# Gathering target rows and residual rows straight from the input tensors, with their own fetch schedule and semaphores, in place of a combined DRAM table

A Trainium2 kernel in raw Bass, reviewed for correctness before it was run.

## The reference

~~~python
import numpy as np
import jax
import jax.numpy as jnp
def _softmax(x, axis=-1):
    return jax.nn.softmax(x, axis=axis)
def _gelu(x):
    return jax.nn.gelu(x, approximate=True)
def _silu(x):
    return jax.nn.silu(x)
def _sigmoid(x):
    return jax.nn.sigmoid(x)
def _layernorm(x, axis=-1, eps=1e-05):
    m = jnp.mean(x, axis=axis, keepdims=True)
    v = jnp.var(x, axis=axis, keepdims=True)
    return (x - m) / jnp.sqrt(v + eps)
def _scatter_add(tgt, idx, src, axis=0):
    return tgt.at[idx].add(src)
def _segment_sum(src, seg, n):
    return jax.ops.segment_sum(src, seg, n)
kernel_name = 'mk_adj_resnorm_d1_adj_r2_8d99d3'
def setup_inputs(seed: int=0):
    np.random.seed(seed)
    _w = jnp.asarray
    def _rec_inputs():
        import jax
        import jax.numpy as jnp
        _gk = jax.random.key(seed)
        x = -0.0005207 + 1.001 * jax.random.normal(jax.random.fold_in(_gk, 1), (2048, 256), jnp.float32)
        _a = jax.random.bernoulli(jax.random.fold_in(_gk, 2), 0.00195312, (2048, 2048))
        adj = _a.astype(jnp.int32)
        _nm = jnp.ones((2048,), dtype=bool)
        nodemask = jnp.where(_nm, 1.0, 0.0).astype(jnp.int32)
        return (x, adj, nodemask)
    x, adj, nodemask = _rec_inputs()
    def _L0_gnn_setup():
        import jax, jax.numpy as jnp
        import numpy as np
        D = 256
        H = 8
        HD = D // H
        EPS = 1e-05
        NEG = -1e+30
        def layer_norm(x, scale, bias):
            mu = jnp.mean(x, axis=-1, keepdims=True)
            var = jnp.mean(jnp.square(x - mu), axis=-1, keepdims=True)
            return (x - mu) * jax.lax.rsqrt(var + EPS) * scale + bias
        key = jax.random.key(seed)
        ks = jax.random.split(key, 16)
        S = T = 2048
        inp = {'h_source': jax.random.normal(ks[0], (S, D), jnp.float32), 'h_target': jax.random.normal(ks[1], (T, D), jnp.float32), 'edge_mask': jax.random.randint(ks[2], (T, S), 0, 2, jnp.int32), 'source_mask': jnp.ones((S,), jnp.int32), 'target_mask': jnp.ones((T,), jnp.int32), 'ln1_scale': jnp.ones((D,), jnp.float32), 'ln1_bias': jnp.zeros((D,), jnp.float32), 'Wq': jax.random.normal(ks[3], (D, D), jnp.float32) / np.sqrt(D), 'bq': jnp.zeros((D,), jnp.float32), 'Wk': jax.random.normal(ks[4], (D, D), jnp.float32) / np.sqrt(D), 'bk': jnp.zeros((D,), jnp.float32), 'Wv': jax.random.normal(ks[5], (D, D), jnp.float32) / np.sqrt(D), 'bv': jnp.zeros((D,), jnp.float32), 'Wo': jax.random.normal(ks[6], (D, D), jnp.float32) / np.sqrt(D), 'bo': jnp.zeros((D,), jnp.float32), 'ln2_scale': jnp.ones((D,), jnp.float32), 'ln2_bias': jnp.zeros((D,), jnp.float32), 'W1': jax.random.normal(ks[7], (D, 4 * D), jnp.float32) / np.sqrt(D), 'W2': jax.random.normal(ks[8], (4 * D, D), jnp.float32) / np.sqrt(4 * D)}
        return inp
    _L0_gnn_all = _L0_gnn_setup()
    _L0_gnn_in = {k: v for k, v in _L0_gnn_all.items() if k in ('h_target', 'ln1_scale', 'ln1_bias', 'Wq', 'bq', 'Wk', 'bk', 'Wv', 'bv', 'Wo', 'bo', 'ln2_scale', 'ln2_bias', 'W1', 'W2')}
    del _L0_gnn_all
    return {'x': x, 'adj': adj, 'nodemask': nodemask, 'L0_gnn_h_target': _L0_gnn_in['h_target'], 'L0_gnn_ln1_scale': _L0_gnn_in['ln1_scale'], 'L0_gnn_ln1_bias': _L0_gnn_in['ln1_bias'], 'L0_gnn_Wq': _L0_gnn_in['Wq'], 'L0_gnn_bq': _L0_gnn_in['bq'], 'L0_gnn_Wk': _L0_gnn_in['Wk'], 'L0_gnn_bk': _L0_gnn_in['bk'], 'L0_gnn_Wv': _L0_gnn_in['Wv'], 'L0_gnn_bv': _L0_gnn_in['bv'], 'L0_gnn_Wo': _L0_gnn_in['Wo'], 'L0_gnn_bo': _L0_gnn_in['bo'], 'L0_gnn_ln2_scale': _L0_gnn_in['ln2_scale'], 'L0_gnn_ln2_bias': _L0_gnn_in['ln2_bias'], 'L0_gnn_W1': _L0_gnn_in['W1'], 'L0_gnn_W2': _L0_gnn_in['W2']}
def reference(x, adj, nodemask, L0_gnn_h_target, L0_gnn_ln1_scale, L0_gnn_ln1_bias, L0_gnn_Wq, L0_gnn_bq, L0_gnn_Wk, L0_gnn_bk, L0_gnn_Wv, L0_gnn_bv, L0_gnn_Wo, L0_gnn_bo, L0_gnn_ln2_scale, L0_gnn_ln2_bias, L0_gnn_W1, L0_gnn_W2):
    import jax
    import jax.numpy as jnp
    def _L0_gnn_ref(h_source, h_target, edge_mask, source_mask, target_mask, ln1_scale, ln1_bias, Wq, bq, Wk, bk, Wv, bv, Wo, bo, ln2_scale, ln2_bias, W1, W2):
        import jax, jax.numpy as jnp
        import numpy as np
        D = 256
        H = 8
        HD = D // H
        EPS = 1e-05
        NEG = -1e+30
        def layer_norm(x, scale, bias):
            mu = jnp.mean(x, axis=-1, keepdims=True)
            var = jnp.mean(jnp.square(x - mu), axis=-1, keepdims=True)
            return (x - mu) * jax.lax.rsqrt(var + EPS) * scale + bias
        smask = (source_mask == 1)[:, None]
        tmask = (target_mask == 1)[:, None]
        hs = layer_norm(h_source, ln1_scale, ln1_bias)
        ht = layer_norm(h_target, ln1_scale, ln1_bias)
        hs = jnp.where(smask, hs, 0.0)
        ht = jnp.where(tmask, ht, 0.0)
        T, S = (ht.shape[0], hs.shape[0])
        q = (ht @ Wq + bq).reshape(T, H, HD) / jnp.sqrt(jnp.float32(HD))
        k = (hs @ Wk + bk).reshape(S, H, HD)
        v = (hs @ Wv + bv).reshape(S, H, HD)
        logits = jnp.einsum('thd,shd->hts', q, k)
        logits = jnp.where(edge_mask[None] != 0, logits, NEG)
        probs = jax.nn.softmax(logits, axis=-1)
        ctx = jnp.einsum('hts,shd->thd', probs, v).reshape(T, D)
        attn = ctx @ Wo + bo
        attn = jnp.where(tmask, attn, 0.0)
        ht = ht + attn
        ht = layer_norm(ht, ln2_scale, ln2_bias)
        ht = jnp.where(tmask, ht, 0.0)
        ff = jax.nn.gelu(ht @ W1) @ W2
        return ht + ff
    x = _layernorm(x + _L0_gnn_ref(x, L0_gnn_h_target, adj, nodemask, nodemask, L0_gnn_ln1_scale, L0_gnn_ln1_bias, L0_gnn_Wq, L0_gnn_bq, L0_gnn_Wk, L0_gnn_bk, L0_gnn_Wv, L0_gnn_bv, L0_gnn_Wo, L0_gnn_bo, L0_gnn_ln2_scale, L0_gnn_ln2_bias, L0_gnn_W1, L0_gnn_W2), axis=-1)
    return x
_drawn_inputs = setup_inputs
def setup_inputs(seed=0):
    import zlib
    import numpy as np
    out = dict(_drawn_inputs(seed))
    spreads = {'L0_gnn_ln1_scale': (1.0, 0.2),
     'L0_gnn_ln1_bias': (0.0, 0.1),
     'L0_gnn_bq': (0.0, 0.415),
     'L0_gnn_bk': (0.0, 0.8),
     'L0_gnn_bv': (0.0, 0.1),
     'L0_gnn_bo': (0.0, 0.1),
     'L0_gnn_ln2_scale': (1.0, 0.2),
     'L0_gnn_ln2_bias': (0.0, 0.1)}
    factors = {}
    for name, (base, spread) in spreads.items():
        noise = np.random.default_rng([zlib.crc32(name.encode()), seed]).standard_normal(out[name].shape)
        drawn = base * np.exp(spread * noise) if base else spread * noise
        out[name] = jnp.asarray(drawn.astype(out[name].dtype))
    for name, factor in factors.items():
        out[name] = (out[name] * factor).astype(out[name].dtype)
    return out
~~~

## The kernel before

This version passed the check below.

Parts that the change does not touch are left out, as marked.

~~~python
from contextlib import ExitStack
import concourse.bass as bass
from concourse import mybir
ALU = mybir.AluOpType
ACT = mybir.ActivationFunctionType
AX = mybir.AxisListType
F32 = mybir.dt.float32
F16 = mybir.dt.float16
BF16 = mybir.dt.bfloat16
I32 = mybir.dt.int32
U32 = mybir.dt.uint32
P = 128
EPS = 1e-5
NEG = -1e30
LOWEST = -3.0e38
HALF_EXPONENT = 1597463007.0
ds = bass.ds
def graph_attention(nc, x, adj, nodemask, h_target, ln1_scale, ln1_bias, Wq, bq, Wk, bk, Wv, bv, Wo, bo,
                    ln2_scale, ln2_bias, W1, W2, out):
    N, D = x.shape
    H = 8
    HD = D // H
    DF = W1.shape[1]
    TILES = N // P
    DK = D // P
    FK = DF // P
    CH = 512
    CT = CH // P
    CHUNKS = N // CH
    Q_SCALE = 1.0 / float(HD) ** 0.5
    KV = 2 * D
    TAB = 2 * D
    SLOTS = [16, 8, 7, 6, 5, 5, 5, 4, 4, 4, 3, 3, 3, 2, 2, 2]
    CLASSES = [9, 8, 7, 6, 5, 4, 3, 2]
    NCLS = len(CLASSES)
    ROOM = [P * sum(s >= d for s in SLOTS) for d in CLASSES]
    ORDER = list(range(TILES - 1, -1, -1))
    PICKS = 16
    EXT = 2 + PICKS
    COLS = sum(2 + s for s in SLOTS)
    col_of = [sum(2 + s for s in SLOTS[:i]) for i in range(TILES)]
    QUARTERS = 4
    QT = TILES // QUARTERS
    UB = 4
    CW = P // UB
    SEG = 128
    SEGS = N // SEG
    KEY = 4096
    STEEP = 1.0e7
    CELLS = QUARTERS * UB
    AR = 6
    ER = 8
    TR = 13
    CR = 3
    YR = 2
    SAVES = 3
    QR = 6
    OWN_RING = 8
    LEAD = 5
    PIECE = 5
    OWN_STEP = [-5, -4, -3, -2, -1, 0, 1, 1, 2, 3, 4, 4, 5, 6, 7, 8]
    OWN_AT = [0, 0, 3, 4, 10, 13, 18, 20, 29, 31, 39]
    ROWS_BY = [(6, 12), (12, 16), (20, 23), (27, 30), (33, 37), (39, 45), (46, 50), (54, 58), (62, 67), (67, 71), (72, 76), (78, 81), (81, 81), (81, 81), (81, 81), (81, 81), (81, 81)]
    STEP_EDGES = [
# ... lines 65 to 82 left out
    RING = 52
    RING_BEGIN = 16
    KV_SLOTS = TILES
    WARM = 32
    HALF = N // 2
    HPG = 4
    GROUPS = H // HPG
    LR = 4
    DENSE_UNITS = TILES * H
    STAT_COLS = TILES * 7
    ctx = ExitStack()
    with ctx:
        def sb(name, shape, dt=F32):
            return ctx.enter_context(nc.sbuf_tensor(name, shape, dt))
        def sem(name):
            return ctx.enter_context(nc.semaphore(name))
        kv_dram = nc.dram_tensor("kv_scratch", (N + 1, KV), F32).ap()
        q_dram = nc.dram_tensor("q_scratch", (N, D), F32).ap()
        tab_dram = nc.dram_tensor("tab_scratch", (N, TAB), F32).ap()
        ctx_dram = nc.dram_tensor("ctx_scratch", (N, D), F32).ap()
        ident = sb("ident", [P, P])
        minus_half = sb("minus_half", [P, 8])
        mean_ones = sb("mean_ones", [P, CW])
        code_weights = sb("code_weights", [P, CW], BF16)
        ones_bf = sb("ones_bf", [P, P], BF16)
        below = sb("below", [P, P], BF16)
        numbers = sb("numbers", [P, P], I32)
        minus_lo = sb("minus_lo", [P, CELLS])
        classes = sb("classes", [P, NCLS], I32)
        room = sb("room", [1, NCLS])
        target_number = sb("target_number", [P, CELLS], I32)
        node_natural = sb("node_natural", [P, TILES])
        node = sb("node", [P, TILES])
        node_target = sb("node_target", [P, QUARTERS, UB], I32)
        ln1_col = sb("ln1_col", [P, 2, DK])
        ln2_col = sb("ln2_col", [P, 2, DK])
        stats = sb("stats", [P, CHUNKS, CT, 6])
        moments = sb("moments", [P, CHUNKS, CT, 2])
# ... lines 121 to 242 left out
        bank = [ctx.enter_context(nc.psum_tensor(f"bank{i}", [P, CH], F32)) for i in range(4)]
        score = [ctx.enter_context(nc.psum_tensor(f"score{i}", [P, HALF], F32)) for i in range(2)]
        banks = [b[:, :] for b in bank] + [score[i][:, j * CH:(j + 1) * CH] for i in range(2) for j in range(2)]
        turn_ps, proj_ps, code_ps = banks[0:2], banks[2:4], banks[4:8]
        ctxt_ps, h2t_ps, attn_ps, ff_ps, hid_ps, own_ps = banks[0][:, 0:D], banks[0][:, D:KV], banks[1], banks[3], banks[4:6], banks[6:8]
        weights_ps = banks[2][:, 0:SLOTS[0] * H].rearrange("p (j h) -> p j h", h=H)
        class_ps, rank_ps, place_ps, mean_ps, tally_ps = banks[4], banks[5], banks[6], banks[0], banks[4]
        turned = bank[0:2]
        ctx_ps = bank[2]
        back_ps = bank[3]
        ln_loaded = sem("ln_loaded")
        wkv_loaded = sem("wkv_loaded")
        bkv_loaded = sem("bkv_loaded")
        wq_loaded = sem("wq_loaded")
        late_loaded = sem("late_loaded")
        bias_loaded = sem("bias_loaded")
        x_loaded = [sem(f"x_loaded{c}") for c in range(CHUNKS)]
        node_loaded = sem("node_loaded")
        adj_loaded = [sem(f"adj_loaded{r}") for r in range(AR)]
        rows_copied = sem("rows_copied")
        const_step = sem("const_step")
        ident_ready = sem("ident_ready")
        const_ready = sem("const_ready")
        natural_loaded = sem("natural_loaded")
        natural_ready = sem("natural_ready")
        node_ready = sem("node_ready")
        stat_step = sem("stat_step")
        var_ready = sem("var_ready")
        rstd_step = sem("rstd_step")
        rstd_ready = sem("rstd_ready")
        normed = sem("normed")
        h_turned = sem("h_turned")
        h_copied = sem("h_copied")
        projected = sem("projected")
        kv_read = sem("kv_read")
# ... lines 278 to 299 left out
        lo_split = sem("lo_split")
        lo_ready = sem("lo_ready")
        apart_step = sem("apart_step")
        lo_ready_late = sem("lo_ready_late")
        placed = sem("placed")
        places_ready = sem("places_ready")
        tally_ready = sem("tally_ready")
        tally_turned = sem("tally_turned")
        flag_ready = sem("flag_ready")
        def pieces_of(m):
            edge = SLOTS[ORDER[m]]
            parts = (edge + PIECE - 1) // PIECE
            return [(edge * k // parts, edge * (k + 1) // parts) for k in range(parts)]
        gathered = [[sem(f"gathered{m}_{a}") for a, _ in pieces_of(m)] for m in range(TILES)]
        own_gathered = [sem(f"own_gathered{r}") for r in range(OWN_RING)]
        rows_loaded = [sem(f"rows_loaded{r}") for r in range(OWN_RING)]
        score_step = sem("score_step")
        shifted = sem("shifted")
        exp_done = sem("exp_done")
        share_step = sem("share_step")
        weigh_step = sem("weigh_step")
        context_ready = sem("context_ready")
        ctxt_turned = sem("ctxt_turned")
        ctxt_copied = sem("ctxt_copied")
        attn_ready = sem("attn_ready")
        y_sum_ready = sem("y_sum_ready")
        stats_done = sem("stats_done")
        moments_done = sem("moments_done")
        centred = sem("centred")
        rstd_late_ready = sem("rstd_late_ready")
        newton_step = sem("newton_step")
# ... lines 331 to 366 left out
        N_LN = 2
        N_LATE = 5
        ENGINES = 5
        QK = N // CH
# ... lines 371 to 373 left out
        def is_last(t):
            return isinstance(t, int) and t == TILES - 1
        def read_flag(eng):
            eng.wait_ge(flag_ready, 1)
            return eng.value_load(dense_flag[0:1, 0:1], min_val=0, max_val=1)
        PER_LIST = 2 + UB + 1 + 3 * UB
        def edges_free(eng, t):
# ... lines 381 to 384 left out
        def own_of(n):
            return n if n < TILES else n + TILES
        def tab_of(n):
            return tab[:, own_of(n) % TR, :]
        ring_at, ring_free = [], []
        for m in range(TILES):
            need = SLOTS[ORDER[m]]
            begin = ring_at[-1] + SLOTS[ORDER[m - 1]] if m else RING_BEGIN
            if begin + need > RING:
                begin = 0
            over = [o for o in range(m) if ring_at[o] < begin + need and begin < ring_at[o] + SLOTS[ORDER[o]]]
            ring_at.append(begin)
            ring_free.append(max(over) + 1 if over else 0)
        KEYS, VALUES = 0, 1
        LEAD_KEYS, LEAD_VALUES = 3, 2
        def stretch_of(name):
            m = int(name[1:].rstrip("abcd"))
            letter = name[1:].lstrip("0123456789")
            a, b = pieces_of(m)["abcd".index(letter) if letter else 0]
            return KEYS if name[0] == "K" else VALUES, m, a, b
        def parts_of(step):
            return [[stretch_of(name) for name in part.split()] for part in STEP_EDGES[step]]
        edge_work = {step: [w for part in parts_of(step) for w in part] for step in range(TILES + 1)}
        for stage, first in ((KEYS, LEAD_KEYS), (VALUES, LEAD_VALUES)):
            assert [w[1:] for some in edge_work.values() for w in some if w[0] == stage] == [
                (m, a, b) for m in range(first, TILES) for a, b in pieces_of(m)]
        own_work = {step: [] for step in range(-LEAD, TILES + 1)}
        for m, step in enumerate(OWN_STEP):
            own_work[step].append(m)
        ROOT = "root"
        lead_fetches = [(0, -1), (0, 0), (0, 1), (1, -1), (ROOT, 0), (2, -1), (1, 0), (ROOT, 1), (1, 1), (3, -1), (ROOT, 2),
                        (2, 0), (2, 1), (4, -1), (ROOT, 3), (3, 0), (ROOT, "res"), (3, 1), (ROOT, 4), (3, 2)]
        rows_to_fetch = [row for row in lead_fetches if row[0] != ROOT]
        edge_rows_left = [(m, j) for m in range(TILES) for j in range(SLOTS[ORDER[m]]) if (m, j) not in rows_to_fetch]
        for k, row in enumerate(edge_rows_left):
            rows_to_fetch += [(LEAD + o, -1) for o, ahead in enumerate(OWN_AT) if ahead == k] + [row]
        def fetches_of(step):
            begin = ROWS_BY[step - 1][1] if step else 0
            lead_rows = len(rows_to_fetch) - len(edge_rows_left) - len(OWN_AT)
            some = rows_to_fetch[lead_rows:]
            return some[begin:ROWS_BY[step][0]], some[ROWS_BY[step][0]:ROWS_BY[step][1]]
        stat_groups, group_at, column_of = [], {}, {}
        def add_group(key, some):
            begin = len(column_of)
            for row in some:
                column_of[row] = len(column_of)
            if some:
                group_at[key] = len(stat_groups)
                stat_groups.append((begin, len(column_of)))
        for lo in (0, TILES):
            if lo:
                for o in range(TILES, 2 * TILES):
                    add_group(("own", o), [("own", o)])
            else:
                for some in (0, 1, 2, 3, "res", 4):
                    add_group(("lead", some), [("res", 0) if some == "res" else ("own", some)])
            for step in range(0 if lo == 0 else -LEAD, TILES + 1):
                some = [("own", own_of(lo + m)) for m in own_work[step]]
                if 0 <= step + 1 < TILES:
                    some.append(("res", lo + step + 1))
                if step > 0:
                    some.append(("y", lo + step - 1))
                add_group((lo, step), some)
        group_of = {row: g for g, (a, b) in enumerate(stat_groups) for row, c in column_of.items() if a <= c < b}
        assert len(column_of) == STAT_COLS
        def on_pool(key):
            return key[0] != "own"
        def powers_until(key):
            return sum(group_at[other] <= group_at[key] for other in group_at if on_pool(other))
        def edge_rows(m):
            return kv_ring[:, ring_at[m]:ring_at[m] + SLOTS[ORDER[m]], :]
        def y_stays(n):
            return TILES - TR <= n < TILES
        def y_at(n):
            return tab[:, n % TR, 0:D] if y_stays(n) else y_out[:, n % YR, :]
        def node_of(n):
            if n >= TILES:
                return node_natural[:, n - TILES:n - TILES + 1]
            at = col_of[ORDER[n]] + 1
            return place_value[:, at:at + 1]
        def save_kv(eng, t):
            eng.wait_ge(kv_read, t + 2)
# ... lines 467 to 470 left out
        def _(sp):
# ... lines 472 to 477 left out
            load_x(0)
            for w, a in enumerate((ln1_scale, ln1_bias)):
                sp.dma_start(ln1_col[:, w, :], a.rearrange("(k p) -> p k", p=P),
                             allow_slow_non_contiguous=True).then_inc(ln_loaded, 16)
            sp.dma_start(node_target[:, :, :], nodemask.rearrange("(q u b) -> u q b", q=QUARTERS, b=UB),
                         allow_slow_non_contiguous=True).then_inc(node_loaded, 16)
            load_x(1)
            load_adj(0)
            load_adj(1)
            load_adj(2)
            load_x(2)
            load_adj(3)
            load_x(3)
            for dst, a in ((bqo[:, 0:D], bq), (bqo[:, D:KV], bo)):
                sp.dma_start(dst, a.rearrange("(a n) -> a n", a=1)).then_inc(bias_loaded, 16)
            for t in range(4, 9):
                load_adj(t)
            for t in range(9, 12):
                load_adj(t)
            for t in range(12, TILES):
                load_adj(t)
            sp.dma_start(wq_sb[:, :, :], Wq.rearrange("(k p) n -> p k n", p=P)).then_inc(wq_loaded, 16)
            for t in range(0, TILES - 6, 2):
                save_kv(sp, t)
            for w, a in enumerate((h_target, x)):
                sp.dma_start(tab_dram[:, w * D:(w + 1) * D], a[:, :]).then_inc(rows_copied, 16)
            for w, a in enumerate((ln2_scale, ln2_bias)):
                sp.dma_start(ln2_col[:, w, :], a.rearrange("(k p) -> p k", p=P),
                             allow_slow_non_contiguous=True).then_inc(late_loaded, 16)
            wait_marked(sp, TILES - 1)
            sp.wait_ge(own_gathered[0], 16)
            for dst, a in ((wo_sb, Wo), (w1_sb, W1), (w2_sb, W2)):
                sp.dma_start(dst[:, :, :], a.rearrange("(k p) n -> p k n", p=P)).then_inc(late_loaded, 16)
            sp.wait_ge(late_loaded, 16 * N_LATE)
            sp.sem_inc(late_done, 1)
            flag = read_flag(sp)
            with sp.If(flag == 0):
                sp.sem_inc(path_done, 1)
            with sp.Else():
                sp.wait_ge(late_done, ENGINES)
                sp.dma_start(node_target[:, :, :].rearrange("p q b -> p (q b)"), nodemask.rearrange("(t p) -> p t", p=P),
                             allow_slow_non_contiguous=True).then_inc(natural_loaded, 16)
                kv_all = kv_dram[1:N + 1, :].rearrange("(t p) n -> p t n", p=P)
                sp.dma_start(k_rows, kv_all[:, :, 0:D]).then_inc(rows_ready, 16)
                sp.dma_start(v_all, kv_all[:, :, D:KV]).then_inc(rows_ready, 16)
                sp.dma_start(adj_tile, adj[0:P, :]).then_inc(adj_again, 16)
# ... lines 524 to 538 left out
                        for g in range(GROUPS):
                            wait_alone(sp, scores_ready, 2 * (t * H + HPG * (g + 1)))
                            load_q(t + 1, g)
                    wait_alone(sp, ctx_ready, GROUPS * (t + 1))
                    sp.dma_start(ctx_dram[ds(t * P, P), :], ctx_norm[:, :]).then_inc(ctx_saved, 16)
                with sp.Fori(0, TILES - 1) as t:
                    attend(t)
                attend(TILES - 1)
                sp.wait_ge(ctx_saved, 16 * TILES)
                sp.dma_start(ctx_rows, ctx_dram.rearrange("(t p) n -> p t n", p=P)).then_inc(ctx_rows_ready, 16)
                sp.sem_inc(path_done, 1)
            sp.wait_ge(path_done, ENGINES)
            for r in range(YR):
                sp.wait_ge(y_saved[r], 16 * (TILES // YR))
            sp.wait_ge(kv_saved, 16 * TILES // 2)
            sp.wait_ge(rows_copied, 32)
            sp.wait_ge(mean_saved, 16)
        @block.gpsimd
        def _(pool):
            pool.memset(ident[:, :], 0.0).then_inc(const_step, 1)
            pool.wait_ge(const_step, 1)
            pool.affine_select(out=ident[:, :], in_=ident[:, :], compare_op=ALU.not_equal, fill=1.0, base=0,
                               pattern=[[-1, P]], channel_multiplier=1).then_inc(const_step, 1)
            pool.wait_ge(const_step, 2)
            pool.memset(minus_half[:, :], -0.5).then_inc(ident_ready, 1)
            pool.wait_ge(ident_ready, 1)
            def rsqrt1(c):
                pool.wait_ge(var_ready, 2 * c + 2)
                pool.tensor_tensor(rstd[:, c, :], var_eps[:, c, :], minus_half[:, 0:CT], ALU.pow).then_inc(rstd_step, 1)
                pool.wait_ge(rstd_step, c + 1)
                pool.tensor_tensor(shift[:, c, :], minus_mean[:, c, :], rstd[:, c, :], ALU.mult).then_inc(rstd_ready, 1)
# ... lines 570 to 608 left out
            pool.memset(row_zero[:, :], 0.0).then_inc(const_step, 1)
            for k, places_of_class in enumerate(ROOM):
                pool.memset(room[:, k:k + 1], float(places_of_class)).then_inc(const_step, 1)
            pool.wait_ge(const_step, 13 + UB + NCLS)
# ... lines 613 to 616 left out
            pool.memset(bias_rows[:, :], 0.0).then_inc(bias_step, 1)
            pool.wait_ge(bias_loaded, 32)
            wait_listing(0)
            pool.tensor_scalar(bqo[:, 0:D], bqo[:, 0:D], Q_SCALE, None, ALU.mult).then_inc(bias_step, 1)
            for w in range(3):
                pool.wait_ge(bias_step, 2 + 3 * w)
                pool.tensor_copy(bias_part, bqo).then_inc(bias_step, 1)
                pool.wait_ge(bias_step, 3 + 3 * w)
                pool.tensor_tensor(bqo, bqo, bias_part, ALU.subtract).then_inc(bias_step, 1)
                pool.wait_ge(bias_step, 4 + 3 * w)
                pool.tensor_copy(bias_rows[32 * w:32 * w + 1, :], bias_part).then_inc(bias_step, 1)
            pool.wait_ge(bias_step, 11)
            pool.sem_inc(bias_ready, 1)
            def fetch(m, j):
                i = ORDER[m]
                col = col_of[i] + (0 if j < 0 else 2 + j)
                at = bass.IndirectOffsetOnAxis(ap=places[:, col:col + 1], axis=0)
                if j < 0:
                    if m >= OWN_RING:
                        pool.wait_ge(centred, group_of["own", m - OWN_RING] + 1)
                    if m == 0:
                        pool.wait_ge(rows_copied, 32)
                    if m >= TR:
                        pool.wait_ge(y_sum_ready, m - TR + 1)
                    pool.indirect_dma_start(tab[:, m % TR, :], None, tab_dram[:, :], at).then_inc(own_gathered[m % OWN_RING], 16)
                else:
                    if (m, j) == (0, 0):
                        pool.wait_ge(kv_saved, 16 * TILES // 2)
                        pool.wait_ge(mean_saved, 16)
                    if j == 0 and ring_at[m] == 0:
                        wait_marked(pool, TILES - 1)
                    if j == 0 and ring_free[m]:
                        pool.wait_ge(context_ready, ring_free[m])
                    piece = [k for k, (a, b) in enumerate(pieces_of(m)) if a <= j < b][0]
                    pool.indirect_dma_start(kv_ring[:, ring_at[m] + j, :], None, kv_dram[:, :], at).then_inc(
                        gathered[m][piece], 16)
            def fetch_dense(o):
                t, r = o % TILES, o % TR
                if o >= TILES + OWN_RING:
                    pool.wait_ge(shift_late_ready, group_of["own", o - OWN_RING] + 1)
                if o - TR < TILES:
                    pool.wait_ge(y_sum_ready, TILES)
                elif o - TR < 2 * TILES:
                    pool.wait_ge(own_turned, o - TR + 1)
                else:
                    pool.wait_ge(y_sum_ready, o - TR - TILES + 1)
                pool.dma_start(tab[:, r, :], tab_dram[t * P:(t + 1) * P, :]).then_inc(rows_loaded[o % OWN_RING], 16)
            def rsqrt_group(key):
                g = group_at[key]
                a, b = stat_groups[g]
                pool.wait_ge(centred, g + 1)
                pool.tensor_tensor(rstd_late[:, a:b], var_late[:, a:b], minus_half[:, 0:b - a], ALU.pow).then_inc(rstd_late_ready, 1)
            def save(n):
                pool.wait_ge(y_ready, n + 1)
                if n < TILES:
                    at = col_of[ORDER[n]]
                    pool.indirect_dma_start(out[:, :], bass.IndirectOffsetOnAxis(ap=places[:, at:at + 1], axis=0),
                                            y_at(n), None).then_inc(y_saved[n % YR], 16)
                else:
                    t = n - TILES
                    pool.dma_start(out[t * P:(t + 1) * P, :], y_at(n)).then_inc(y_saved[n % YR], 16)
            def finish(lo):
                hi = lo + TILES
                if lo == 0:
                    for m, j in lead_fetches:
                        if m == ROOT:
                            rsqrt_group(("lead", j))
                        else:
                            fetch(m, j)
                saved, drained = lo, False
                for s in range(lo if lo == 0 else lo - LEAD, hi + 1):
                    step = s - lo
                    if lo == 0:
                        for m, j in fetches_of(step)[0]:
                            fetch(m, j)
                    else:
                        for m in own_work[step]:
                            fetch_dense(own_of(lo + m))
                    if (lo, step) in group_at and on_pool((lo, step)):
                        rsqrt_group((lo, step))
                    if lo == 0:
                        for m, j in fetches_of(step)[1]:
                            fetch(m, j)
                    all_gathered = lo > 0 or ROWS_BY[step] == ROWS_BY[-1]
                    if lo == 0 and all_gathered and not drained:
                        pool.drain()
                        drained = True
                    upto = s if all_gathered or not y_stays(s - 1) else 0
                    for n in range(saved, upto if s == hi else min(upto, saved + SAVES)):
                        save(n)
                        saved = n + 1
# ... lines 708 to 723 left out
        def _(pe):
# ... lines 725 to 796 left out
            pe.wait_ge(classed, 1)
            pe.matmul(class_ps[:, 0:1], classes_flat, ones_bf[:, 0:1], start=True, stop=True).then_inc(class_summed, 1)
            pe.matmul(rank_ps[:, 0:P], below[:, :], classes_flat, start=True, stop=False)
            pe.wait_ge(class_spread, 1)
            pe.matmul(rank_ps[:, 0:P], class_total[:, :], below[:, :], start=False, stop=True).then_inc(rank_summed, 1)
            pe.wait_ge(spread_ready, NCLS)
            for g in (2, 0, 3, 1):
# ... lines 804 to 840 left out
            def project_out(n):
                if n == 0:
                    pe.wait_ge(late_loaded, 16 * N_LATE)
                if n > 0:
                    pe.wait_ge(h2_ready, n)
# ... lines 846 to 873 left out
            def mlp_out(n, half):
                pe.wait_ge(gelu_ready, 2 * n + half + 1)
                if half == 0 and n > 0:
                    pe.wait_ge(y_sum_ready, n)
                for f in range(FK // 2 * half, FK // 2 * (half + 1)):
                    pe.matmul(ff_ps[:, 0:D], gelu_t[:, n % 2, f, :], w2_sb[:, f, :], start=(f == 0), stop=False,
# ... lines 880 to 1040 left out
        def _(act):
# ... lines 1042 to 1126 left out
            def exponential(m):
                act.wait_ge(shifted, m + 1)
                part = logits[:, m % 3, 0:SLOTS[ORDER[m]], :]
                act.activation(part, part, ACT.Exp).then_inc(exp_done, 1)
            def exponentials(some):
                for stage, m, _, b in some:
                    if stage == KEYS and b == SLOTS[ORDER[m]]:
# ... lines 1134 to 1178 left out
            def copy_h2(n):
# ... lines 1180 to 1182 left out
                for k in range(DK):
                    act.activation(h2_t[:, n % 2, k, :], h2t_ps[:, k * P:(k + 1) * P], ACT.Identity,
                                   bias=ln2_col[:, 1, k:k + 1], scale=ln2_col[:, 0, k:k + 1]).then_inc(h2_copied, 1)
            def finish(lo):
                hi = lo + TILES
# ... lines 1188 to 1303 left out
        def _(dve):
            dve.wait_ge(ident_ready, 1)
            def unit_stats(c):
# ... lines 1307 to 1312 left out
                dve.wait_ge(stat_step, 2 * CT * c + 2 * CT)
                dve.tensor_scalar(var_eps[:, c, :], moments[:, c, :, 1], EPS, None, ALU.add).then_inc(var_ready, 1)
                dve.tensor_scalar(minus_mean[:, c, :], moments[:, c, :, 0], -1.0, None, ALU.mult).then_inc(var_ready, 1)
            def add_bias(t):
                dve.wait_ge(projected, t + 1)
# ... lines 1318 to 1325 left out
            def split_keys(q):
# ... lines 1327 to 1329 left out
                dve.wait_ge(pick_step, base + 1)
                dve.tensor_scalar(cand_source[:, :], cand_i[:, :], KEY - 1, None, ALU.bitwise_and).then_inc(pick_step, 1)
                for b in range(UB):
                    dve.tensor_scalar(bits[:, b, :], cand_i[:, :], KEY.bit_length() - 1 + b, 1, ALU.logical_shift_right,
# ... lines 1334 to 1400 left out
            dve.wait_ge(pick_step, listed)
            dve.tensor_scalar(found[:, last_quarter, :], ext[:, last_quarter, 2:EXT], 0.0, None, ALU.is_gt).then_inc(pick_step, 1)
            dve.wait_ge(pick_step, listed + 1)
            dve.tensor_reduce(tally[:, 1, last_quarter], found[:, last_quarter, :], AX.X, ALU.add).then_inc(pick_step, 1)
# ... lines 1405 to 1421 left out
            dve.wait_ge(pick_step, listed + 5)
            dve.tensor_scalar(rank_hi[:, :], rank_i[:, :], P.bit_length() - 1, None, ALU.logical_shift_right).then_inc(pick_step, 1)
            dve.tensor_scalar(rank_lo[:, :], rank_i[:, :], P - 1, None, ALU.bitwise_and).then_inc(lo_split, 1)
            dve.wait_ge(pick_step, listed + 6)
            dve.tensor_tensor(hi_hot[:, :, :],
# ... lines 1427 to 1450 left out
            dve.wait_ge(wq_loaded, 16)
            dve.tensor_scalar(wq_sb[:, :, :], wq_sb[:, :, :], Q_SCALE, None, ALU.mult).then_inc(node_ready, 1)
            dve.wait_ge(placed, 1)
            dve.tensor_scalar(places[:, :], place_ps[:, 0:COLS], float(N), None, ALU.min).then_inc(places_ready, 1)
            dve.tensor_scalar(place_mask[:, :], place_ps[:, 0:COLS], 0.0, NEG, ALU.is_equal, ALU.mult).then_inc(places_ready, 1)
            dve.tensor_copy(place_value[:, :], place_ps[:, 0:COLS]).then_inc(places_ready, 1)
# ... lines 1457 to 1462 left out
            def set_flag():
# ... lines 1464 to 1466 left out
                dve.wait_ge(pick_step, base + 2)
                dve.tensor_scalar(faults[:, 1:2], edge_total[:, :], float(N * N), None, ALU.not_equal).then_inc(pick_step, 1)
                dve.wait_ge(pick_step, base + 3)
                dve.tensor_reduce(dense_flag[:, :], faults[:, :], AX.X, ALU.max).then_inc(flag_ready, 1)
# ... lines 1471 to 1510 left out
            def weigh_values(m, a, b):
# ... lines 1512 to 1529 left out
                if a == 0 and b < edge:
                    return
                dve.wait_ge(weigh_step, weighed)
                before = edge_rows(m)[:, 0, D:KV]
                other = values[:, 1, :] if a == 0 else values[:, 0, :]
                if b < edge:
                    dve.tensor_tensor(before, before, other, ALU.add).then_inc(weigh_step, 1)
                    weighed += 1
                else:
                    if m >= CR:
                        dve.wait_ge(ctxt_turned, m - CR + 1)
                    dve.tensor_tensor(context[:, m % CR, :], before, other, ALU.add).then_inc(context_ready, 1)
            def weigh_edges(some):
                for stage, m, a, b in some:
                    if stage == KEYS:
                        weigh_keys(m, a, b)
                    else:
                        weigh_values(m, a, b)
            def add_x(n):
                dve.wait_ge(ff_ready, n + 1)
                if n >= 2:
                    dve.wait_ge(y_ready, n - 1)
                dve.scalar_tensor_tensor(out=y_sum[:, n % 2, :], in0=ff_ps[:, 0:D], scalar=node_of(n),
                                         in1=tab_of(n)[:, D:TAB], op0=ALU.mult, op1=ALU.add).then_inc(y_sum_ready, 1)
            def wait_own(o):
                if o < TILES:
                    dve.wait_ge(own_gathered[o % OWN_RING], 16 * (o // OWN_RING + 1))
                else:
                    dve.wait_ge(rows_loaded[o % OWN_RING], 16 * ((o - TILES) // OWN_RING + 1))
            stats_taken = 0
            def take_stats(key, own, n_res, n_y):
                nonlocal stats_taken
                g = group_at[key]
                a, b = stat_groups[g]
                begin = stats_taken
                rows = []
                for i, o in enumerate(own):
                    wait_own(o)
                    rows.append((stats_own[:, i, :], column_of["own", o]))
                    dve.bn_stats(stats_own[:, i, :], tab[:, o % TR, 0:D]).then_inc(stats_done, 1)
                if n_y is not None:
                    dve.wait_ge(y_sum_ready, n_y + 1)
                    rows.append((stats_late[:, 1, :], column_of["y", n_y]))
                    dve.bn_stats(stats_late[:, 1, :], y_sum[:, n_y % 2, :]).then_inc(stats_done, 1)
                if n_res is not None:
                    dve.wait_ge(attn_ready, n_res + 1)
                    rows.append((stats_late[:, 0, :], column_of["res", n_res]))
                    dve.bn_stats(stats_late[:, 0, :], attn_ps[:, 0:D]).then_inc(stats_done, 1)
                for i, (found_stats, column) in enumerate(rows):
                    dve.wait_ge(stats_done, begin + i + 1)
                    dve.bn_aggr(moments_late[:, column, :], found_stats).then_inc(moments_done, 1)
                stats_taken += len(rows)
                dve.wait_ge(moments_done, stats_taken)
                dve.tensor_scalar(var_late[:, a:b], moments_late[:, a:b, 1], EPS, None, ALU.add).then_inc(centred, 1)
            newton_steps = 0
            def newton(a, b):
                nonlocal newton_steps
                var, root, product = var_late[:, a:b], rstd_late[:, a:b], product_late[:, a:b]
                dve.tensor_scalar(root.bitcast(I32), var.bitcast(I32), -0.5, HALF_EXPONENT, ALU.mult, ALU.add).then_inc(newton_step, 1)
                newton_steps += 1
                for _ in range(3):
                    dve.wait_ge(newton_step, newton_steps)
                    dve.tensor_tensor(product, root, root, ALU.mult).then_inc(newton_step, 1)
                    dve.wait_ge(newton_step, newton_steps + 1)
                    dve.scalar_tensor_tensor(out=product, in0=product, scalar=-0.5, in1=var, op0=ALU.mult,
                                             op1=ALU.mult).then_inc(newton_step, 1)
                    dve.wait_ge(newton_step, newton_steps + 2)
                    dve.scalar_tensor_tensor(out=root, in0=product, scalar=1.5, in1=root, op0=ALU.add,
                                             op1=ALU.mult).then_inc(newton_step, 1)
                    newton_steps += 3
# ... lines 1600 to 1655 left out
            with dve.Else():
# ... lines 1657 to 1673 left out
                def negate(t, h):
                    dve.wait_ge(masked, 2 * (t * H + h) + 2)
                    dve.tensor_scalar(negmax[:, h:h + 1], rowmax[:, h, 1:2], -1.0, None, ALU.mult).then_inc(negmax_ready, 1)
                def copy_quarter(t, h, q, free):
                    u = t * H + h
# ... lines 1679 to 1736 left out
_INS = ["x", "adj", "nodemask", "L0_gnn_h_target", "L0_gnn_ln1_scale", "L0_gnn_ln1_bias", "L0_gnn_Wq", "L0_gnn_bq",
        "L0_gnn_Wk", "L0_gnn_bk", "L0_gnn_Wv", "L0_gnn_bv", "L0_gnn_Wo", "L0_gnn_bo", "L0_gnn_ln2_scale",
        "L0_gnn_ln2_bias", "L0_gnn_W1", "L0_gnn_W2"]
def kernel(**inputs):
# ... lines 1741 to 1746 left out
    for name in _INS:
        a = _np.ascontiguousarray(inputs[name])
        arrays[f"in_{name}_dram"] = a
        args.append(nc.dram_tensor(f"in_{name}_dram", a.shape, _mybir.dt.from_np(a.dtype), kind="ExternalInput").ap())
    shape = inputs["x"].shape
    args.append(nc.dram_tensor("out_0_dram", shape, _mybir.dt.float32, kind="ExternalOutput").ap())
# ... lines 1753 to 1756 left out
~~~

## The change

The change removes the scratch table that joined `h_target` and `x` in DRAM, along with the two copies that filled it. The pool queue now gathers the `h_target` half of each `tab` row directly, and gathers the `x` half later under a separate `x_gathered` ring, since only `add_x` needs it. `X_AT` places the residual gathers among the edge gathers, and `fetches_of` is rewritten so that `ROWS_BY` still counts only the other rows. The first gathers no longer wait for a DRAM-to-DRAM copy.

~~~diff
--- before.py
+++ after.py
@@ -97,9 +97,8 @@
         def sem(name):
             return ctx.enter_context(nc.semaphore(name))
         kv_dram = nc.dram_tensor("kv_scratch", (N + 1, KV), F32).ap()
         q_dram = nc.dram_tensor("q_scratch", (N, D), F32).ap()
-        tab_dram = nc.dram_tensor("tab_scratch", (N, TAB), F32).ap()
         ctx_dram = nc.dram_tensor("ctx_scratch", (N, D), F32).ap()
         ident = sb("ident", [P, P])
         minus_half = sb("minus_half", [P, 8])
         mean_ones = sb("mean_ones", [P, CW])
@@ -258,9 +257,8 @@
         bias_loaded = sem("bias_loaded")
         x_loaded = [sem(f"x_loaded{c}") for c in range(CHUNKS)]
         node_loaded = sem("node_loaded")
         adj_loaded = [sem(f"adj_loaded{r}") for r in range(AR)]
-        rows_copied = sem("rows_copied")
         const_step = sem("const_step")
         ident_ready = sem("ident_ready")
         const_ready = sem("const_ready")
         natural_loaded = sem("natural_loaded")
@@ -311,9 +309,9 @@
             parts = (edge + PIECE - 1) // PIECE
             return [(edge * k // parts, edge * (k + 1) // parts) for k in range(parts)]
         gathered = [[sem(f"gathered{m}_{a}") for a, _ in pieces_of(m)] for m in range(TILES)]
         own_gathered = [sem(f"own_gathered{r}") for r in range(OWN_RING)]
-        rows_loaded = [sem(f"rows_loaded{r}") for r in range(OWN_RING)]
+        x_gathered = [sem(f"x_gathered{r}") for r in range(OWN_RING)]
         score_step = sem("score_step")
         shifted = sem("shifted")
         exp_done = sem("exp_done")
         share_step = sem("share_step")
@@ -410,20 +408,25 @@
                 (m, a, b) for m in range(first, TILES) for a, b in pieces_of(m)]
         own_work = {step: [] for step in range(-LEAD, TILES + 1)}
         for m, step in enumerate(OWN_STEP):
             own_work[step].append(m)
-        ROOT = "root"
-        lead_fetches = [(0, -1), (0, 0), (0, 1), (1, -1), (ROOT, 0), (2, -1), (1, 0), (ROOT, 1), (1, 1), (3, -1), (ROOT, 2),
+        ROOT, RESIDUAL = "root", -2
+        X_AT = [0, 0, 3, 4, 10, 13, 18, 20, 29, 31, 39, 45, 52, 60, 68, 76]
+        lead_fetches = [(0, -1), (0, 0), (0, 1), (1, -1), (ROOT, 0), (1, 0), (2, -1), (ROOT, 1), (1, 1), (3, -1), (ROOT, 2),
                         (2, 0), (2, 1), (4, -1), (ROOT, 3), (3, 0), (ROOT, "res"), (3, 1), (ROOT, 4), (3, 2)]
         rows_to_fetch = [row for row in lead_fetches if row[0] != ROOT]
         edge_rows_left = [(m, j) for m in range(TILES) for j in range(SLOTS[ORDER[m]]) if (m, j) not in rows_to_fetch]
         for k, row in enumerate(edge_rows_left):
+            rows_to_fetch += [(m, RESIDUAL) for m, ahead in enumerate(X_AT) if ahead == k]
             rows_to_fetch += [(LEAD + o, -1) for o, ahead in enumerate(OWN_AT) if ahead == k] + [row]
         def fetches_of(step):
-            begin = ROWS_BY[step - 1][1] if step else 0
-            lead_rows = len(rows_to_fetch) - len(edge_rows_left) - len(OWN_AT)
+            lead_rows = len(rows_to_fetch) - len(edge_rows_left) - len(OWN_AT) - len(X_AT)
             some = rows_to_fetch[lead_rows:]
-            return some[begin:ROWS_BY[step][0]], some[ROWS_BY[step][0]:ROWS_BY[step][1]]
+            other = [k + 1 for k, row in enumerate(some) if row[1] != RESIDUAL]
+            def upto(count):
+                return other[count - 1] if count else 0
+            begin = upto(ROWS_BY[step - 1][1]) if step else 0
+            return some[begin:upto(ROWS_BY[step][0])], some[upto(ROWS_BY[step][0]):upto(ROWS_BY[step][1])]
         stat_groups, group_at, column_of = [], {}, {}
         def add_group(key, some):
             begin = len(column_of)
             for row in some:
@@ -495,18 +498,15 @@
             for t in range(9, 12):
                 load_adj(t)
             for t in range(12, TILES):
                 load_adj(t)
+            for w, a in enumerate((ln2_scale, ln2_bias)):
+                sp.dma_start(ln2_col[:, w, :], a.rearrange("(k p) -> p k", p=P),
+                             allow_slow_non_contiguous=True).then_inc(late_loaded, 16)
             sp.dma_start(wq_sb[:, :, :], Wq.rearrange("(k p) n -> p k n", p=P)).then_inc(wq_loaded, 16)
             for t in range(0, TILES - 6, 2):
                 save_kv(sp, t)
-            for w, a in enumerate((h_target, x)):
-                sp.dma_start(tab_dram[:, w * D:(w + 1) * D], a[:, :]).then_inc(rows_copied, 16)
-            for w, a in enumerate((ln2_scale, ln2_bias)):
-                sp.dma_start(ln2_col[:, w, :], a.rearrange("(k p) -> p k", p=P),
-                             allow_slow_non_contiguous=True).then_inc(late_loaded, 16)
             wait_marked(sp, TILES - 1)
-            sp.wait_ge(own_gathered[0], 16)
             for dst, a in ((wo_sb, Wo), (w1_sb, W1), (w2_sb, W2)):
                 sp.dma_start(dst[:, :, :], a.rearrange("(k p) n -> p k n", p=P)).then_inc(late_loaded, 16)
             sp.wait_ge(late_loaded, 16 * N_LATE)
             sp.sem_inc(late_done, 1)
@@ -550,9 +550,8 @@
             sp.wait_ge(path_done, ENGINES)
             for r in range(YR):
                 sp.wait_ge(y_saved[r], 16 * (TILES // YR))
             sp.wait_ge(kv_saved, 16 * TILES // 2)
-            sp.wait_ge(rows_copied, 32)
             sp.wait_ge(mean_saved, 16)
         @block.gpsimd
         def _(pool):
             pool.memset(ident[:, :], 0.0).then_inc(const_step, 1)
@@ -628,18 +627,22 @@
             pool.wait_ge(bias_step, 11)
             pool.sem_inc(bias_ready, 1)
             def fetch(m, j):
                 i = ORDER[m]
-                col = col_of[i] + (0 if j < 0 else 2 + j)
+                col = col_of[i] + (0 if j in (-1, RESIDUAL) else 2 + j)
                 at = bass.IndirectOffsetOnAxis(ap=places[:, col:col + 1], axis=0)
-                if j < 0:
+                if j == -1:
                     if m >= OWN_RING:
                         pool.wait_ge(centred, group_of["own", m - OWN_RING] + 1)
-                    if m == 0:
-                        pool.wait_ge(rows_copied, 32)
                     if m >= TR:
                         pool.wait_ge(y_sum_ready, m - TR + 1)
-                    pool.indirect_dma_start(tab[:, m % TR, :], None, tab_dram[:, :], at).then_inc(own_gathered[m % OWN_RING], 16)
+                    pool.indirect_dma_start(tab[:, m % TR, 0:D], None, h_target[:, :], at).then_inc(own_gathered[m % OWN_RING], 16)
+                elif j == RESIDUAL:
+                    if m >= OWN_RING:
+                        pool.wait_ge(y_sum_ready, m - OWN_RING + 1)
+                    if m >= TR:
+                        pool.wait_ge(y_sum_ready, m - TR + 1)
+                    pool.indirect_dma_start(tab[:, m % TR, D:TAB], None, x[:, :], at).then_inc(x_gathered[m % OWN_RING], 16)
                 else:
                     if (m, j) == (0, 0):
                         pool.wait_ge(kv_saved, 16 * TILES // 2)
                         pool.wait_ge(mean_saved, 16)
@@ -659,9 +662,10 @@
                 elif o - TR < 2 * TILES:
                     pool.wait_ge(own_turned, o - TR + 1)
                 else:
                     pool.wait_ge(y_sum_ready, o - TR - TILES + 1)
-                pool.dma_start(tab[:, r, :], tab_dram[t * P:(t + 1) * P, :]).then_inc(rows_loaded[o % OWN_RING], 16)
+                pool.dma_start(tab[:, r, 0:D], h_target[t * P:(t + 1) * P, :]).then_inc(own_gathered[o % OWN_RING], 16)
+                pool.dma_start(tab[:, r, D:TAB], x[t * P:(t + 1) * P, :]).then_inc(own_gathered[o % OWN_RING], 16)
             def rsqrt_group(key):
                 g = group_at[key]
                 a, b = stat_groups[g]
                 pool.wait_ge(centred, g + 1)
@@ -1546,17 +1550,20 @@
                     else:
                         weigh_values(m, a, b)
             def add_x(n):
                 dve.wait_ge(ff_ready, n + 1)
+                if n < TILES:
+                    dve.wait_ge(x_gathered[n % OWN_RING], 16 * (n // OWN_RING + 1))
                 if n >= 2:
                     dve.wait_ge(y_ready, n - 1)
                 dve.scalar_tensor_tensor(out=y_sum[:, n % 2, :], in0=ff_ps[:, 0:D], scalar=node_of(n),
                                          in1=tab_of(n)[:, D:TAB], op0=ALU.mult, op1=ALU.add).then_inc(y_sum_ready, 1)
             def wait_own(o):
                 if o < TILES:
                     dve.wait_ge(own_gathered[o % OWN_RING], 16 * (o // OWN_RING + 1))
                 else:
-                    dve.wait_ge(rows_loaded[o % OWN_RING], 16 * ((o - TILES) // OWN_RING + 1))
+                    dve.wait_ge(own_gathered[o % OWN_RING],
+                                16 * (TILES // OWN_RING) + 32 * ((o - TILES) // OWN_RING + 1))
             stats_taken = 0
             def take_stats(key, own, n_res, n_y):
                 nonlocal stats_taken
                 g = group_at[key]
~~~

## The check

The check is the build for the chip, then a run in the instruction-level simulator with its race detector on. The run must end, and the outputs must be finite and agree with the reference within bounds. The ways it can end:

A. it passes
B. a data race: two accesses to the same memory (SBUF, PSUM or DRAM) that nothing orders, a PSUM bank conflict among them
C. a semaphore race: a wait that different increments can meet, or an increment or clear that is not ordered with a wait and can change what the wait sees
D. deadlock or hang: instructions wait on each other for ever, whether the build finds the cycle, the simulator stops, or the run times out
E. NaN or inf turns up in an output or on the way
F. wrong values: finite, but they differ from the reference by more than the check allows
G. a read of memory that was never written or still holds another tile's data, or an access out of bounds
H. the build refuses the kernel: no space, an operand or instruction that the hardware rules do not allow, or a check of the builder such as low-precision accumulation
I. the chip stops the program with an error

## The review, before the run

**Fetch schedule (highest risk).** `SLOTS` sums to 79. `lead_fetches` has 20 entries, 6 of them `ROOT`. That leaves 14 rows: five own rows and nine edge rows, (0,0) to (3,2). So `edge_rows_left` holds 70 rows, and `k` runs from 0 to 69. `OWN_AT` adds 11, which gives the 81 that ends `ROWS_BY`.

`X_AT` has 16 entries and its last is 76. The test `if ahead == k` never holds for it, so `(15, RESIDUAL)` is never put in the list. Only 15 residual rows enter, yet the slice start subtracts 16:

- `rows_to_fetch` has 14 + 70 + 11 + 15 = 110 rows.
- `lead_rows` = 110 - 70 - 11 - 16 = 13, while the lead really has 14 rows.
- `some[0]` is therefore `(3, 2)`, the last lead row, which `lead_fetches` has just issued.

**First consequence: a repeated gather.** At step 0 the pool issues `fetch(3, 2)` again, straight after the first one. Both write `kv_ring[:, ring_at[3] + 2, :]`. For `j == 2` the branch contains no wait, so only their place in the queue separates the writes. The Trainium skill's DMA page (DMA: Bandwidth & Descriptors) says that DMAs on one queue are not ordered in their writes; only a wait on the completion semaphore orders them. The two writes are unordered.

`gathered[3][0]` now receives 64 where the three rows of that piece give 48. A consumer waiting for 48 can pass with any three of the four gathers done, so the repeated write is also unordered against the DVE's use of the slot.

**Second consequence: rows that never come.** `some` now holds 82 non-residual rows, and `upto(81)` stops before the last of them, `(15, 15)`. The last piece of `m = 15` is rows 12 to 15; its semaphore reaches 48 of 64. Separately, `add_x(15)` waits for `x_gathered[7]` at 32, but only `m = 7` increments it, to 16. The run cannot end even if the repeated gather is tolerated. No visible assert checks the length of the list against `X_AT`.

**What comes first.** The repeated gather happens at the start of step 0, and the missing rows matter only at the tail. An online race detector meets the write-write conflict first. A detector that treats one queue as FIFO would not report this write-write conflict, and one that reports only after the run would leave the hang as the result. The existing rings of eight semaphores, each with a wait before reuse, suggest that DMAs on one queue are treated as unordered.

**Checked and found safe:**
- `own_gathered` in the sparse path: `fetch(m, -1)` for `m >= 8` still waits on `centred` for `m - 8`, so each wait has one possible set of increments.
- `x_gathered` for `m >= 8` waits for `y_sum_ready` at `m - 7`, after `add_x(m - 8)` has consumed the earlier count.
- Slot reuse in `tab` modulo 13: both halves wait for `y_sum_ready` at `m - 12` when `m >= TR`. The two gathers write disjoint columns `0:D` and `D:TAB`.
- A retained `y` goes into `0:D` only, and `y_stays` gives distinct slots for 3 to 15.
- Dense path counts: 16 own gathers leave 32 on each semaphore, then two DMAs add 32 per row. `wait_own` uses that base and step.
- Shapes: `h_target` and `x` are (N, D) and use the same target index that `tab_dram` used, so the bounds are unchanged.
- Numerics are unchanged where the rows arrive.

**Less certain.** SP no longer waits for `own_gathered[0]` before loading `Wo`, `W1` and `W2`. `wait_marked(sp, TILES - 1)` remains. Whether those tiles share storage with later placement scratch is not visible. It looks like a pacing wait.

The least trustworthy place is `X_AT` ending in 76 together with `- len(X_AT)` in `lead_rows`.

A 1%, B 53%, C 9%, D 33%, E 0%, F 1%, G 1%, H 2%, I 0%.

Forecast: B

## The result

The version failed with a data race.

~~~text
RaceCondition: Single-core race (core 0)
WRITE(arena) without proper synchronization with prior op WRITE(arena) that updates gathered3_0 to 48, but this WRITE only waited on gathered3_0 >= 0. Both are SDMA packets (numbered per (queue, engine) ring, over the whole run, in the order their producers registered them): prior is packets on SWDGE queue 0 (qPoolDynamic) engines 0,1,2,3,4,5,6,7,8,9,10,11,12,13,14,15 (#13 on engine 0); current is packets on SWDGE queue 0 (qPoolDynamic) engines 0,1,2,3,4,5,6,7,8,9,10,11,12,13,14,15 (#14 on engine 0): same ring (engine 0), but no packet from #13 up to (not including) #14 carries DMB or WB, and  [cut]
Prior Instruction I-406 :  PL DMACopy out=[dt.float32@arena_set+12288:[[26624, 128], [1, 512]]] in=[dt.float32@kv_scratch_set:[[512, 2049], [1, 512]], dt.uint32@places_set+98:[[111, 128], [1, 1]], R[Pool_last_index_404]] queue=qPoolDynamic mode=Copy oob_is_err=True cce_op=AluOpType.bypass single_packet=False ant_dge_precooked=False  update:S[gathered3_0]+=16
Current Instruction I-409 :  PL DMACopy out=[dt.float32@arena_set+12288:[[26624, 128], [1, 512]]] in=[dt.float32@kv_scratch_set:[[512, 2049], [1, 512]], dt.uint32@places_set+98:[[111, 128], [1, 1]], R[Pool_last_index_407]] queue=qPoolDynamic mode=Copy oob_is_err=True cce_op=AluOpType.bypass single_packet=False ant_dge_precooked=False  update:S[gathered3_0]+=16
~~~

## The repair

A later version passed the same check. Against the failing version:

~~~diff
--- before.py
+++ after.py
@@ -404,19 +404,19 @@
             return [[stretch_of(name) for name in part.split()] for part in STEP_EDGES[step]]
         edge_work = {step: [w for part in parts_of(step) for w in part] for step in range(TILES + 1)}
         for stage, first in ((KEYS, LEAD_KEYS), (VALUES, LEAD_VALUES)):
             assert [w[1:] for some in edge_work.values() for w in some if w[0] == stage] == [
                 (m, a, b) for m in range(first, TILES) for a, b in pieces_of(m)]
         own_work = {step: [] for step in range(-LEAD, TILES + 1)}
         for m, step in enumerate(OWN_STEP):
             own_work[step].append(m)
         ROOT, RESIDUAL = "root", -2
-        X_AT = [0, 0, 3, 4, 10, 13, 18, 20, 29, 31, 39, 45, 52, 60, 68, 76]
+        X_AT = [0, 0, 3, 4, 10, 13, 18, 20, 29, 31, 39, 44, 49, 54, 60, 66]
         lead_fetches = [(0, -1), (0, 0), (0, 1), (1, -1), (ROOT, 0), (1, 0), (2, -1), (ROOT, 1), (1, 1), (3, -1), (ROOT, 2),
                         (2, 0), (2, 1), (4, -1), (ROOT, 3), (3, 0), (ROOT, "res"), (3, 1), (ROOT, 4), (3, 2)]
         rows_to_fetch = [row for row in lead_fetches if row[0] != ROOT]
         edge_rows_left = [(m, j) for m in range(TILES) for j in range(SLOTS[ORDER[m]]) if (m, j) not in rows_to_fetch]
         for k, row in enumerate(edge_rows_left):
             rows_to_fetch += [(m, RESIDUAL) for m, ahead in enumerate(X_AT) if ahead == k]
             rows_to_fetch += [(LEAD + o, -1) for o, ahead in enumerate(OWN_AT) if ahead == k] + [row]
         def fetches_of(step):
             lead_rows = len(rows_to_fetch) - len(edge_rows_left) - len(OWN_AT) - len(X_AT)
~~~

## Why

**The fault.** The last entry of `X_AT`, 76, lies outside the range of the index it is compared with. The test `if ahead == k` runs inside `for k, row in enumerate(edge_rows_left)`.

`SLOTS` sums to 79, and `lead_fetches` already holds nine edge rows, so `edge_rows_left` has 70 rows and `k` stops at 69. The row `(15, RESIDUAL)` is never put in the list, so 15 residual rows enter it. The slice start still counts 16, in `- len(edge_rows_left) - len(OWN_AT) - len(X_AT)`.

The list has 14 lead rows + 70 + 11 + 15 = 110. Then `lead_rows` = 110 - 70 - 11 - 16 = 13, one short of the 14 lead rows. So `some[0]` is `(3, 2)`, the row that ends `lead_fetches`. The pool issues it there, and again as the first row of step 0 in `finish`.

**How the message comes about.** Three of its numbers fit `fetch(3, 2)`:

- **Index column.** `ORDER[3]` is 12, and `col_of[12]` is 12 × 2 + 70 = 94. The column is 94 + 2 + 2 = 98, as in `places_set+98`.
- **Destination.** `ring_at` runs 16, 18, 20, 22, so the ring slot is 24. 24 × 512 = 12288, as in `arena_set+12288`, if `kv_ring` begins the arena.
- **Semaphore.** Tile 3 has three rows in one piece, so the third gather brings `gathered3_0` to 48.

The two instructions have the same destination, source and index column. The branch for an edge row contains no wait when `j == 2`, so the second write "only waited on gathered3_0 >= 0". Sharing the ring does not order them, since no packet from the first up to the second "carries DMB or WB".

**What lay behind it.** Every step's slice was shifted by one row. `upto(81)` stopped before `(15, 15)`, and `add_x(15)` would have waited for `x_gathered[7]` at 32 when only 16 can come. Ordering the two gathers alone would therefore have left a hang on the sparse path (not run).

**The repair.** It changes only `X_AT`, whose last entry is now 66. That is below 70, so all 16 residual rows enter the list. `lead_rows` becomes 111 - 97 = 14, and `some` begins at the first row after the lead. It holds 81 non-residual rows, the total in `ROWS_BY`, so the last edge row is issued too.

This cures the fault: the repeated gather no longer exists, and the missing rows are fetched. No wait was added to quiet the checker.

The four new values 44, 49, 54 and 60 replace 45, 52, 60 and 68, all of which were within range. They play no part in the arithmetic; they move gathers, and the waits before them, earlier. Whether lowering the last value alone would pass is not run.

**Not settled.** The run stopped at the first conflict, so the hang was not seen. The lines in which the DVE waits on `gathered` are left out.

## On a chip

The repeated gather alone would copy the same bytes to the same slot, but as the Trainium skill's page "DMA: Bandwidth & Descriptors" says, DMAs on one queue are not ordered in their writes, and the surplus increment could let a wait for 48 pass before all three rows have landed. The same wrong count would also hang the chip on the sparse path, because `(15, 15)` and `(15, RESIDUAL)` are never gathered: `add_x(15)`, if the DVE reaches it, waits for an increment of `x_gathered[7]` that is never issued. The hang rests on the code's counts; no chip run is shown.

## The review in hindsight

The review was right, both on the letter and on the cause. The deciding step was to count the range of `k`: 79 slots less nine lead edge rows leaves 70, so "The test `if ahead == k` never holds for it". It then carried the missing row into `lead_rows` = 13 and identified the repeated row as `(3, 2)`, which is the row in the message.

It also found the second failure, the hang from the missing rows of tile 15, and had to choose which comes first. It placed the repeated gather at the start of step 0 and the missing rows at the tail, which gives the race.

Its doubt was whether the detector treats one queue as FIFO or reports only after the run. It argued against the first from the eight-semaphore rings, which is indirect evidence. The DMA page's rule, already cited there, was the stronger ground, and the message agrees with the rule.

## What to carry to other kernels

When rows are merged into a schedule by matching positions against a loop index, check that every position lies within the range of that index, and that as many rows entered the list as later arithmetic subtracts. One row silently dropped can shift a slice, so that one DMA is issued twice and another never. Two DMAs from one queue into the same bytes are not ordered by the queue, even when they carry the same data; a wait on the first one's completion semaphore before the second is issued orders them. An assert on the length of the built list, or on each expected row being fetched exactly once, would expose such a fault at build time.
